# A change to a kernel

A Trainium2 kernel in raw Bass. Each change is traced through the code before it is run; then its result is given, and at the end why.

## The inputs

The reference program's inputs, by name, type and shape:

~~~text
L0_attn_data: float32 [2, 512, 512]
L0_attn_weight: float32 [512, 512]
L0_attn_mask: int32 [512, 512]
L0_ffn_w_gate: float32 [1376, 512]
L0_ffn_b_gate: float32 [1376]
L0_ffn_w_up: float32 [1376, 512]
L0_ffn_b_up: float32 [1376]
L0_ffn_w_down: float32 [512, 1376]
L0_ffn_b_down: float32 [512]
L1_attn_Wqkv: float32 [512, 384]
L1_attn_bqkv: float32 [384]
L1_attn_Wo: float32 [128, 512]
L1_attn_bo: float32 [512]
L1_ffn_w_gate: float32 [1376, 512]
L1_ffn_w_up: float32 [1376, 512]
L1_ffn_w_down: float32 [512, 1376]
~~~

## The kernel

This version passes the check below. Parts that the changes do not touch are left out, as marked.

~~~python
from contextlib import ExitStack
import concourse.bass as bass
from concourse import mybir
P = 128
D = 512
KC = D // P
SEQ = 512
TT = SEQ // P
NSTREAM = 2
INTER = 1376
NI = -(-INTER // P)
BLK = 32
EPS = 1e-5
QSCALE = 128.0
ATT_SCALE = 1.0 / float(P) ** 0.5
NPASS = 2 * NSTREAM
ALU = mybir.AluOpType
ACT = mybir.ActivationFunctionType
F32 = mybir.dt.float32
F32R = mybir.dt.float32r
BF16 = mybir.dt.bfloat16
I16 = mybir.dt.int16
I32 = mybir.dt.int32
AX = mybir.AxisListType.X
def build_two_layers(nc, x_in, w_mix, mask, ffn_gu, ffn_d, b_gate, b_up, b_down, w_qkv, b_qk, b_v,
                     w_o, b_o, identity, block_ones, out):
    with ExitStack() as ctx:
        def sb(name, shape, dt=F32):
            return ctx.enter_context(nc.sbuf_tensor(name, shape, dt))
        def sem(name):
            return ctx.enter_context(nc.semaphore(name))
# ... lines 32 to 42 left out
        g_hi = sb("g_hi", [P, 2, SEQ], F32R)
        g_lo = sb("g_lo", [P, 2, SEQ], F32R)
        z = sb("z", [P, TT, D])
        y = sb("y", [P, TT, D])
        mag = sb("mag", [P, SEQ])
        sgn = sb("sgn", [P, SEQ], BF16)
        rnd = sb("rnd", [P, SEQ], I16)
        over = sb("over", [P, SEQ], BF16)
        floor = sb("floor", [P, SEQ], BF16)
        signed = sb("signed", [P, SEQ], BF16)
        stage = sb("stage", [P, KC, D])
        maskb = sb("maskb", [P, KC, D], I32)
        wide_hi = sb("wide_hi", [P, KC, D], F32R)
        wide_lo = sb("wide_lo", [P, KC, D], F32R)
# ... lines 57 to 60 left out
        qkv = sb("qkv", [P, 3, SEQ])
        qkv_hi = sb("qkv_hi", [P, 3, SEQ], F32R)
        qkv_lo = sb("qkv_lo", [P, 3, SEQ], F32R)
        prob = sb("prob", [P, 2, SEQ])
        out_mag = y
        out_sgn = prob[:].rearrange("p a b -> p (a b)").bitcast(BF16).rearrange("p (t b) -> p t b", t=TT)
        ident = sb("ident", [P, P])
        ones_blk = sb("ones_blk", [P, P])
        blk_rows = sb("blk_rows", [P, KC * D // BLK])
# ... lines 70 to 76 left out
        stats = sb("stats", [P, 2, TT, 6])
        mv = sb("mv", [P, 2, TT, 2])
        var_eps = sb("var_eps", [P, 2, TT])
        rstd = sb("rstd", [P, 2, TT])
        neg_mr = sb("neg_mr", [P, TT])
        minus_half = sb("minus_half", [P, TT])
        row_max = sb("row_max", [P, 2])
        neg_max = sb("neg_max", [P, 2])
        row_sum = sb("row_sum", [P, 2])
        inv_sum = sb("inv_sum", [P, 2])
        acc = ctx.enter_context(nc.psum_tensor("acc", [P, TT, D], F32))
        ring = ctx.enter_context(nc.psum_tensor("ring", [P, 4, 512], F32))
        x_loaded = [sem(f"x_loaded{t}") for t in range(NSTREAM * TT)]
# ... lines 90 to 94 left out
        in_stats, in_aggr, in_var, in_rstd = map(sem, ["in_stats", "in_aggr", "in_var", "in_rstd"])
        y_ready, transposed, xT_hi_ready, xT_lo_ready = map(
            sem, ["y_ready", "transposed", "xT_hi_ready", "xT_lo_ready"])
        acc_ready, z_ready, mag_ready, sgn_ready, out_mag_ready, out_sgn_ready, out_stats, out_aggr, out_var, out_rstd, out_nmr, u_ready, x_updated = map(
            sem, ["acc_ready", "z_ready", "mag_ready", "sgn_ready", "out_mag_ready", "out_sgn_ready", "out_stats", "out_aggr", "out_var", "out_rstd",
                  "out_nmr", "u_ready", "x_updated"])
        blk_summed, blk_spread, keep_ready, mix_hi_ready, mix_lo_ready = map(
            sem, ["blk_summed", "blk_spread", "keep_ready", "mix_hi_ready", "mix_lo_ready"])
        masked = [sem(f"masked{k}") for k in range(KC)]
        wgu_hi_ready, wgu_lo_ready, wd_hi_ready, wd_lo_ready = map(
            sem, ["wgu_hi_ready", "wgu_lo_ready", "wd_hi_ready", "wd_lo_ready"])
        gate_ready, up_ready, down_done, silu_done, prod_ready, g_hi_ready, g_ready, trunc_step = map(
            sem, ["gate_ready", "up_ready", "down_done", "silu_done", "prod_ready", "g_hi_ready",
                  "g_ready", "trunc_step"])
# ... lines 109 to 111 left out
        scored, maxed, max_scaled, exp_done, sum_inverted, prob_ready = map(
            sem, ["scored", "maxed", "max_scaled", "exp_done", "sum_inverted", "prob_ready"])
        prob_transposed, pT_hi_ready, pT_lo_ready = map(
            sem, ["prob_transposed", "pT_hi_ready", "pT_lo_ready"])
        mixed, oT_hi_ready, oT_lo_ready = map(sem, ["mixed", "oT_hi_ready", "oT_lo_ready"])
        half_set = sem("half_set")
        def f32(ap):
            return ap.bitcast(F32)
        def pass_bank(p):
            return (2 * NI * p) % 4
        def bank(r):
            return ring[:, r % 4, :]
        def tok(t):
            return slice(t * P, (t + 1) * P)
        def wait_acc_free(eng, n, t):
            if 1 <= n <= 2:
                eng.wait_ge(u_ready, 4 * (n - 1) + t + 1)
            elif 3 <= n <= 6:
                eng.wait_ge(z_ready, 4 * (n - 3) + t + 1)
            elif n == 7:
                eng.wait_ge(out_mag_ready, t + 1)
        def mask_weights(eng, k):
            return eng.tensor_tensor(f32(maskb[:, k]).rearrange("p (b c) -> p b c", c=BLK),
                                     stage[:, k].rearrange("p (b c) -> p b c", c=BLK),
                                     keep[:, k].unsqueeze(2).broadcast_to([P, D // BLK, BLK]), ALU.mult)
        def wait_down(eng, p, i, off=0):
            if i == 1 and p > 0:
                eng.wait_ge(acc_ready, 4 * (p + 1 if p <= NSTREAM else p + 3) + TT)
            elif i >= 2 or p > 0:
                eng.wait_ge(down_done, off + ((NI - 1) * p + max(i - 1, 0)))
        n_out = [1, 2, 5, 6]
        n_in = [3, 4, 7, None]
        block = ctx.enter_context(nc.Block())
        @block.sync
        def _(sp):
# ... lines 147 to 184 left out
                for i in range(NI - 3, NI):
                    load(i)
            for t in range(NSTREAM * TT):
                sp.wait_ge(x_updated, 3 * NSTREAM * TT + t + 1)
                sp.dma_start(out[t], x[:, t]).then_inc(stored, 16)
            sp.wait_ge(stored, 16 * NSTREAM * TT)
        @block.gpsimd
        def _(pool):
            G = nc.gpsimd
            G.memset(minus_half[:], -0.5).then_inc(half_set, 1)
            pool.wait_ge(half_set, 1)
            def before(n):
                pool.wait_ge(in_var, n + 1)
                G.tensor_tensor(rstd[:, 0], var_eps[:, 0], minus_half[:], ALU.pow).then_inc(in_rstd, 1)
            def after(n):
                pool.wait_ge(out_var, n + 1)
                G.tensor_tensor(rstd[:, 1], var_eps[:, 1], minus_half[:], ALU.pow).then_inc(out_rstd, 1)
# ... lines 202 to 209 left out
            def tile(g, par, ahead=True):
                if ahead:
                    split_gu_lo(g + 2, par)
                split_d_lo(g, par)
            def ffn(p):
                g0, last = NI * p, p == NPASS - 1
                if not last:
                    after(n_out[p])
                for i in range(3):
                    tile(g0 + i, (g0 + i) % 2)
                    if i == 1 and not last:
                        before(n_in[p])
                if last:
                    after(n_out[p])
                if p == 0:
                    pool.wait_ge(attw_hi_ready, 1)
                    G.tensor_tensor(wqkv_lo[:].rearrange("p k m -> p (k m)"), stage[:, 0:3].rearrange("p a b -> p (a b)"),
                                    f32(wqkv_hi[:].rearrange("p k m -> p (k m)")), ALU.subtract).then_inc(attw_lo_ready, 1)
                    pool.wait_ge(attw_hi_ready, 2)
                    G.tensor_tensor(wo_lo[:], stage[:, 3], f32(wo_hi[:]), ALU.subtract).then_inc(attw_lo_ready, 1)
                with pool.Fori(0, (NI - 3) // 2 - last) as j:
                    for h in (3, 4):
                        tile(2 * j + (g0 + h), (g0 + h) % 2)
                if last:
                    for i in (NI - 2, NI - 1):
                        tile(g0 + i, (g0 + i) % 2, ahead=False)
            def attention(s):
                n = 3 + s
                after(n)
                for t in range(TT):
                    pool.wait_ge(u_ready, 4 * n + t + 1)
                    x_t = x[:, 4 * (n % 2) + t]
                    G.tensor_tensor(x_t, x_t, z[:, t], ALU.add).then_inc(x_updated, 1)
                before(n + 2)
            before(0)
            for k in range(KC // 2, KC):
                pool.wait_ge(keep_ready, 1)
                pool.wait_ge(mix_loaded, 16)
                mask_weights(G, k).then_inc(masked[k], 1)
            before(1)
            for g in range(2):
                split_gu_lo(g, g)
            after(0)
# ... lines 253 to 256 left out
            attention(1)
            ffn(2)
            ffn(3)
            for t in range(TT):
                pool.wait_ge(out_var, 8 + t)
                G.tensor_tensor(rstd[:, 1, t:t + 1], var_eps[:, 1, t:t + 1], minus_half[:, 0:1], ALU.pow).then_inc(out_rstd, 1)
        @block.scalar
        def _(act):
            def split_gu_hi(g, par):
                act.wait_ge(gu_loaded[par], (g // 2 + 1) * 16 if isinstance(g, int) else g * 8 + (16 - 8 * par))
                src = raw_gu[:, par].rearrange("p (a b) -> p a b", a=2)
                nc.scalar.copy(wgu_hi[:, par].rearrange("p a k m -> p a (k m)"), src).then_inc(wgu_hi_ready, 1)
            def split_d_hi(g, par):
                act.wait_ge(d_loaded[par], (g // 2 + 1) * 16 if isinstance(g, int) else g * 8 + (16 - 8 * par))
                nc.scalar.copy(wd_hi[:, par], raw_d[:, par]).then_inc(wd_hi_ready, 1)
            def xT_hi_tiles(n, r):
                s = n % 2
                for t in range(TT):
                    act.wait_ge(transposed, 4 * n + t + 1)
                    nc.scalar.copy(xT_hi[:, s, :, tok(t)],
                                   bank(r + t).rearrange("p (k m) -> p k m", k=KC)).then_inc(xT_hi_ready, 1)
            def normalise(n, tiles=range(TT)):
                for t in tiles:
                    act.wait_ge(out_nmr, n + 1 + (t if n == 7 else 0))
                    src = acc if n < 2 else z
                    if n < 2 and n > 0:
                        act.wait_ge(x_updated, 4 * (n - 1) + t + 1)
                    nc.scalar.activation(z[:, t], src[:, t], ACT.Identity, bias=neg_mr[:, t:t + 1],
                                         scale=rstd[:, 1, t:t + 1]).then_inc(u_ready, 1)
            def magnitudes(n, tiles=range(TT)):
                for t in tiles:
                    act.wait_ge(acc_ready, 4 * n + t + 1)
                    if n == 6:
                        act.wait_ge(transposed, 4 * 8)
                    else:
                        act.wait_ge(z_ready, 4 * (6 - 2) + t + 1)
                    nc.scalar.activation(out_sgn[:, t], acc[:, t], ACT.Sign).then_inc(out_sgn_ready, 1)
                    nc.scalar.activation(out_mag[:, t], acc[:, t], ACT.Abs, scale=QSCALE).then_inc(out_mag_ready, 1)
            def tile(p, i, par, b, first=False, ahead=True, j=None):
                layer, down_wait = p // NSTREAM, (p, i, 0 if j is None else 2 * j)
                g = NI * p + i
                if j is not None:
# ... lines 299 to 344 left out
            def attention(s):
# ... lines 346 to 353 left out
                def exp(t):
                    m = 4 * s + t
                    act.wait_ge(max_scaled, m + 1)
                    if m >= 2:
                        act.wait_ge(prob_transposed, m - 1)
                    nc.scalar.activation(prob[:, m % 2], acc[:, t], ACT.Exp, bias=neg_max[:, m % 2:m % 2 + 1],
                                         scale=ATT_SCALE, accum_out=row_sum[:, m % 2:m % 2 + 1]).then_inc(exp_done, 1)
                def pT_hi(t):
                    act.wait_ge(prob_transposed, 4 * s + t + 1)
                    nc.scalar.copy(wide_hi[:, :, tok(t)],
                                   bank(r + 3 + t).rearrange("p (k m) -> p k m", k=KC)).then_inc(pT_hi_ready, 1)
                def oT_hi(h):
                    act.wait_ge(mixed, 2 * s + h + 1)
                    c = slice(h * SEQ // 2, (h + 1) * SEQ // 2)
                    nc.scalar.copy(qkv_hi[:, 0, c], bank(r + 3)[:, c]).then_inc(oT_hi_ready, 1)
                normalise(3 + s, (0, 1))
                exp(0)
                exp(1)
                normalise(3 + s, (2, 3))
                pT_hi(0)
                exp(2)
                act.wait_ge(v_full, s + 1)
                nc.scalar.copy(qkv_hi[:, 2], qkv[:, 2]).then_inc(v_hi_ready, 1)
                pT_hi(1)
                exp(3)
                pT_hi(2)
                oT_hi(0)
                pT_hi(3)
                oT_hi(1)
                xT_hi_tiles(5 + s, r)
            xT_hi_tiles(0, 0)
            for k in range(KC):
                act.wait_ge(masked[k], 1)
                nc.scalar.copy(wide_hi[:, k], f32(maskb[:, k])).then_inc(mix_hi_ready, 1)
            xT_hi_tiles(1, 0)
            for g in range(2):
                split_gu_hi(g, g)
            normalise(0)
            xT_hi_tiles(2, 0)
            act.wait_ge(bias_loaded, 16 * 6)
            ffn(0)
            ffn(1)
# ... lines 396 to 402 left out
        def _(dve):
            V = nc.vector
            def stats_before(n):
                s = n % 2
                for t in range(TT):
                    if n < 2:
                        dve.wait_ge(x_loaded[4 * s + t], 16)
                    else:
                        dve.wait_ge(x_updated, 4 * (n - 2) + t + 1)
                    V.bn_stats(stats[:, 0, t], x[:, 4 * s + t]).then_inc(in_stats, 1)
                for t in range(TT):
                    dve.wait_ge(in_stats, 4 * n + t + 1)
                    V.bn_aggr(mv[:, 0, t], stats[:, 0, t]).then_inc(in_aggr, 1)
                dve.wait_ge(in_aggr, 4 * n + TT)
                V.tensor_scalar(var_eps[:, 0], mv[:, 0, :, 1], EPS, None, ALU.add).then_inc(in_var, 1)
            def scale_before(n):
                dve.wait_ge(in_rstd, n + 1)
                for t in range(TT):
                    if n >= 1:
                        dve.wait_ge(transposed, 4 * (n - 1) + t + 1)
                    V.tensor_scalar(y[:, t], x[:, 4 * (n % 2) + t], mv[:, 0, t, 0:1], rstd[:, 0, t:t + 1],
                                    ALU.subtract, ALU.mult).then_inc(y_ready, 1)
            def xT_low(n, r):
                s = n % 2
                for t in range(TT):
                    dve.wait_ge(xT_hi_ready, 4 * n + t + 1)
                    V.tensor_tensor(xT_lo[:, s, :, tok(t)], bank(r + t).rearrange("p (k m) -> p k m", k=KC),
                                    f32(xT_hi[:, s, :, tok(t)]), ALU.subtract).then_inc(xT_lo_ready, 1)
            def truncate(mag_ap, sgn_ap, dst, count, done, wait_sgn, dst_free=None):
                V.tensor_scalar(rnd[:], mag_ap, 128.0, None, ALU.min).then_inc(trunc_step, 1)
                dve.wait_ge(trunc_step, count + 1)
                V.tensor_tensor(over[:], mag_ap, rnd[:], ALU.is_lt).then_inc(trunc_step, 1)
                dve.wait_ge(trunc_step, count + 2)
                V.tensor_tensor(floor[:], rnd[:], over[:], ALU.subtract).then_inc(trunc_step, 1)
                dve.wait_ge(trunc_step, count + 3)
                wait_sgn()
                V.tensor_tensor(signed[:], floor[:], sgn_ap, ALU.mult).then_inc(trunc_step, 1)
                dve.wait_ge(trunc_step, count + 4)
                if dst_free is not None:
                    dst_free()
                V.tensor_scalar(dst, signed[:], 127.0, None, ALU.min).then_inc(done, 1)
            def truncate_result(n, t):
                dve.wait_ge(out_mag_ready, 4 * (n - 6) + t + 1)
                if n == 7:
                    dve.wait_ge(x_updated, 4 * 6 + t + 1)
                truncate(out_mag[:, t], out_sgn[:, t], z[:, t], trunc_count(n, t), z_ready,
                         lambda: dve.wait_ge(out_sgn_ready, 4 * (n - 6) + t + 1))
            def result_stats(n, t):
                if n >= 2:
                    dve.wait_ge(z_ready, 4 * (n - 2) + t + 1)
                    src = z
                else:
                    dve.wait_ge(acc_ready, 4 * n + t + 1)
                    src = acc
                V.bn_stats(stats[:, 1, t], src[:, t]).then_inc(out_stats, 1)
                return src
            def variances(n):
                for t in range(TT):
                    dve.wait_ge(out_stats, 4 * n + t + 1)
                    V.bn_aggr(mv[:, 1, t], stats[:, 1, t]).then_inc(out_aggr, 1)
                dve.wait_ge(out_aggr, 4 * n + TT)
# ... lines 464 to 472 left out
            def shift_after(n):
                dve.wait_ge(out_rstd, n + 1)
                V.scalar_tensor_tensor(out=neg_mr[:], in0=mv[:, 1, :, 0], scalar=-1.0, in1=rstd[:, 1],
                                       op0=ALU.mult, op1=ALU.mult).then_inc(out_nmr, 1)
            def shift_last(t):
                dve.wait_ge(out_rstd, 8 + t)
                V.scalar_tensor_tensor(out=neg_mr[:, t:t + 1], in0=mv[:, 1, t, 0:1], scalar=-1.0, in1=rstd[:, 1, t:t + 1],
                                       op0=ALU.mult, op1=ALU.mult).then_inc(out_nmr, 1)
            def residual(n, tiles=range(TT)):
                s = n % 2
                for t in tiles:
                    dve.wait_ge(u_ready, 4 * n + t + 1)
                    V.tensor_tensor(x[:, 4 * s + t], x[:, 4 * s + t], z[:, t], ALU.add).then_inc(x_updated, 1)
            def trunc_count(n, t):
                if n == 7:
                    return 4 * (2 * NI + TT + t)
                return 4 * (NI + t + (1 if t >= 2 else 0))
            def pass_trunc_count(p, i):
                if p == 2:
                    return 4 * i
                return 4 * (NI + i + (TT if i >= 1 else 2))
            def tile(p, i, par, b, first=False, truncs=0, j=None):
                layer, down_wait = p // NSTREAM, (p, i, 0 if j is None else 2 * j)
                g = NI * p + i
                if j is not None:
                    i, g = 2 * j + i, 2 * j + g
                dve.wait_ge(silu_done, g + 1)
                dve.wait_ge(up_ready, g + 1)
                if layer == 0:
                    if not first:
                        dve.wait_ge(g_ready, g - 1)
                    V.scalar_tensor_tensor(out=prod[:, par], in0=bank(b + 1), scalar=bu[:, bass.ds(i, 1)],
                                           in1=sil[:, par], op0=ALU.add, op1=ALU.mult).then_inc(prod_ready, 1)
                else:
                    dve.wait_ge(g_ready, g - 1)
                    V.tensor_tensor(prod[:, par], bank(b + 1), sil[:, par], ALU.mult).then_inc(prod_ready, 1)
                if layer == 0:
                    dve.wait_ge(g_hi_ready, g + 1)
                    V.tensor_tensor(g_lo[:, par], prod[:, par], f32(g_hi[:, par]), ALU.subtract).then_inc(g_ready, 1)
                else:
                    dve.wait_ge(mag_ready, g - (NSTREAM * NI - 1))
                    truncate(mag[:], sgn[:], g_hi[:, par], truncs, g_ready,
                             lambda: dve.wait_ge(sgn_ready, g - (NSTREAM * NI - 1)),
                             lambda: wait_down(dve, *down_wait))
            def ffn(p):
                g0, last = NI * p, p == NPASS - 1
                r0 = pass_bank(p)
                def one(i):
                    tile(p, i, (g0 + i) % 2, r0 + 2 * i, first=p == 0 and i < 2,
                         truncs=pass_trunc_count(p, i) if p >= 2 else 0)
                if last:
                    truncate_result(6, 0)
                    truncate_result(6, 1)
                    one(0)
                    truncate_result(6, 2)
                    truncate_result(6, 3)
                    one(1)
                    for t in range(TT):
                        result_stats(6, t)
# ... lines 532 to 553 left out
            def attention(s):
                r, c = pass_bank(2), 3 + s
                def softmax_max(t):
                    m = 4 * s + t
                    q = slice(m % 2, m % 2 + 1)
                    dve.wait_ge(scored, m + 1)
                    V.reduce_max(row_max[:, q], acc[:, t], AX).then_inc(maxed, 1)
                    dve.wait_ge(maxed, m + 1)
                    if m >= 2:
                        dve.wait_ge(exp_done, m - 1)
                    V.tensor_scalar(neg_max[:, q], row_max[:, q], -ATT_SCALE, None, ALU.mult).then_inc(max_scaled, 1)
                def softmax_scale(t):
                    m = 4 * s + t
                    q = slice(m % 2, m % 2 + 1)
                    dve.wait_ge(exp_done, m + 1)
                    V.reciprocal(inv_sum[:, q], row_sum[:, q]).then_inc(sum_inverted, 1)
                    dve.wait_ge(sum_inverted, m + 1)
                    V.tensor_scalar(prob[:, m % 2], prob[:, m % 2], inv_sum[:, q], None, ALU.mult).then_inc(prob_ready, 1)
                def pT_low(t):
                    dve.wait_ge(pT_hi_ready, 4 * s + t + 1)
                    V.tensor_tensor(wide_lo[:, :, tok(t)], bank(r + 3 + t).rearrange("p (k m) -> p k m", k=KC),
                                    f32(wide_hi[:, :, tok(t)]), ALU.subtract).then_inc(pT_lo_ready, 1)
                def oT_low(h):
                    dve.wait_ge(oT_hi_ready, 2 * s + h + 1)
                    q = slice(h * SEQ // 2, (h + 1) * SEQ // 2)
                    V.tensor_tensor(qkv_lo[:, 0, q], bank(r + 3)[:, q], f32(qkv_hi[:, 0, q]),
                                    ALU.subtract).then_inc(oT_lo_ready, 1)
# ... lines 581 to 585 left out
                softmax_max(0)
                softmax_max(1)
                softmax_scale(0)
                dve.wait_ge(v_prod, s + 1)
                V.tensor_tensor(qkv[:, 2].rearrange("p (t d) -> p t d", t=TT),
                                bank(r + 2).rearrange("p (t d) -> p t d", t=TT),
                                bv[:].unsqueeze(1).broadcast_to([P, TT, P]), ALU.add).then_inc(v_full, 1)
                softmax_max(2)
                softmax_scale(1)
                pT_low(0)
                softmax_max(3)
                softmax_scale(2)
                dve.wait_ge(v_hi_ready, s + 1)
                V.tensor_tensor(qkv_lo[:, 2], qkv[:, 2], f32(qkv_hi[:, 2]), ALU.subtract).then_inc(v_lo_ready, 1)
                pT_low(1)
                softmax_scale(3)
                pT_low(2)
                stats_before(c + 2)
                oT_low(0)
                pT_low(3)
                scale_before(c + 2)
                oT_low(1)
                xT_low(c + 2, r)
            stats_before(0)
            scale_before(0)
            dve.wait_ge(mask_loaded, 16)
            V.reduce_sum(blk_rows[:], maskb[:].rearrange("p k (b c) -> p (k b) c", c=BLK), AX).then_inc(blk_summed, 1)
            dve.wait_ge(blk_spread, 1)
            V.tensor_scalar(keep[:].rearrange("p k b -> p (k b)"), acc[:, 0, 0:KC * D // BLK], 0.0, None,
                            ALU.is_gt).then_inc(keep_ready, 1)
            dve.wait_ge(keep_ready, 1)
            dve.wait_ge(mix_loaded, 16)
            for k in range(KC // 2):
                mask_weights(V, k).then_inc(masked[k], 1)
            xT_low(0, 0)
            for k in range(KC):
                dve.wait_ge(mix_hi_ready, k + 1)
                V.tensor_tensor(wide_lo[:, k], f32(maskb[:, k]), f32(wide_hi[:, k]), ALU.subtract).then_inc(mix_lo_ready, 1)
            stats_before(1)
            scale_before(1)
            xT_low(1, 0)
# ... lines 627 to 636 left out
            attention(1)
            ffn(2)
            ffn(3)
            for t in range(TT):
                truncate_result(7, t)
                result_stats(7, t)
                dve.wait_ge(out_stats, 4 * 7 + t + 1)
                V.bn_aggr(mv[:, 1, t], stats[:, 1, t]).then_inc(out_aggr, 1)
                dve.wait_ge(out_aggr, 4 * 7 + t + 1)
                V.tensor_scalar(var_eps[:, 1, t:t + 1], mv[:, 1, t, 1:2], EPS, None, ALU.add).then_inc(out_var, 1)
                if t >= 1:
                    shift_last(t - 1)
                if t >= 2:
                    residual(7, (t - 2,))
            shift_last(TT - 1)
            residual(7, (TT - 2, TT - 1))
        @block.tensor
        def _(pe):
            def product(dst, w, m, start, stop):
                terms = [(a, b) for a, b in ((w[0], m[0]), (w[0], m[1]), (w[1], m[0])) if a is not None and b is not None]
                for q, (a, b) in enumerate(terms):
# ... lines 658 to 668 left out
            def linear(n, w_hi, w_lo, before_last=None):
                s = n % 2
                for k in range(KC):
                    if n == 0:
                        pe.wait_ge(mix_lo_ready, k + 1)
                    if k == KC - 1 and before_last is not None:
                        before_last()
                    for t in range(TT):
# ... lines 677 to 704 left out
            def ffn(p):
                s, g0, layer = p % NSTREAM, NI * p, p // NSTREAM
                n = (2 if layer == 0 else 6) + s
                r0 = pass_bank(p)
                def gu(i, j=0, used=True):
                    gate_up(s, 2 * j + (g0 + i) if not isinstance(j, int) else g0 + i, (g0 + i) % 2, r0 + 2 * i, used)
                def dn(i, j=0, **kw):
                    down(layer, n, 2 * j + (g0 + i) if not isinstance(j, int) else g0 + i, (g0 + i) % 2, **kw)
                pe.wait_ge(xT_lo_ready, 4 * n + TT)
                gu(0, used=False)
                gu(1, used=False)
                gu(2)
                dn(0, start=True)
                with pe.Fori(0, (NI - 3) // 2) as j:
                    for h in range(2):
                        gu(3 + h, j)
                        dn(1 + h, j)
                dn(NI - 2)
                if n_in[p] is not None:
                    def free(t):
                        g = g0 + NI - 2 + t // 2
                        pe.wait_ge(silu_done if t % 2 == 0 else prod_ready, g + 1)
                    transposes(n_in[p], r0 + 2 * NI, free)
                dn(NI - 1, stop=True)
            def attention(s):
# ... lines 730 to 735 left out
                def prob_transpose(t):
                    m = 4 * s + t
                    pe.wait_ge(prob_ready, m + 1)
                    for k in range(KC):
                        ins = nc.tensor.transpose(bank(r + 3 + t)[:, tok(k)], prob[:, m % 2, tok(k)], ident[:])
                    ins.then_inc(prob_transposed, 1)
                def mix(h):
                    q = slice(h * SEQ // 2, (h + 1) * SEQ // 2)
# ... lines 744 to 798 left out
def kernel(L0_attn_data, L0_attn_weight, L0_attn_mask, L0_ffn_w_gate, L0_ffn_b_gate, L0_ffn_w_up, L0_ffn_b_up,
# ... lines 800 to 838 left out
    args = [nc.dram_tensor(k, a.shape, mybir.dt.from_np(a.dtype), kind="ExternalInput").ap()
            for k, a in arrays.items()]
    args.append(nc.dram_tensor("out_dram", (NSTREAM * TT, P, D), F32, kind="ExternalOutput").ap())
# ... lines 842 to 845 left out
~~~

## The check

Each version is built for the chip and then run in the instruction-level simulator with its race detector on. The run must end, and the outputs must be finite and agree with the reference within bounds. A version can fail by a data race, a semaphore race, a deadlock, NaN or inf, wrong values, a read of memory that it has not written, or a refusal by the build. The simulator fills memory that was never written with NaN and refuses most reads of bytes that still belong to an earlier tile.

## Change 1, to the kernel above

~~~diff
--- before.py
+++ after.py
@@ -46,10 +46,10 @@
         y = sb("y", [P, TT, D])
         mag = sb("mag", [P, SEQ])
         sgn = sb("sgn", [P, SEQ], BF16)
-        rnd = sb("rnd", [P, SEQ], I16)
-        over = sb("over", [P, SEQ], BF16)
-        floor = sb("floor", [P, SEQ], BF16)
-        signed = sb("signed", [P, SEQ], BF16)
+        rnd = sb("rnd", [P, 2, SEQ], I16)
+        over = sb("over", [P, 2, SEQ], BF16)
+        floor = sb("floor", [P, 2, SEQ], BF16)
+        signed = sb("signed", [P, 2, SEQ], BF16)
         stage = sb("stage", [P, KC, D])
         maskb = sb("maskb", [P, KC, D], I32)
         wide_hi = sb("wide_hi", [P, KC, D], F32R)
@@ -61,9 +61,9 @@
         qkv = sb("qkv", [P, 3, SEQ])
         qkv_hi = sb("qkv_hi", [P, 3, SEQ], F32R)
         qkv_lo = sb("qkv_lo", [P, 3, SEQ], F32R)
-        prob = sb("prob", [P, 2, SEQ])
+        prob = sb("prob", [P, TT, SEQ])
         out_mag = y
-        out_sgn = prob[:].rearrange("p a b -> p (a b)").bitcast(BF16).rearrange("p (t b) -> p t b", t=TT)
+        out_sgn = prob[:].rearrange("p a b -> p (a b)").bitcast(BF16).rearrange("p (t b) -> p t b", t=TT)[:, :, 0:SEQ]
         ident = sb("ident", [P, P])
         ones_blk = sb("ones_blk", [P, P])
         blk_rows = sb("blk_rows", [P, KC * D // BLK])
@@ -79,11 +79,12 @@
         var_eps = sb("var_eps", [P, 2, TT])
         rstd = sb("rstd", [P, 2, TT])
         neg_mr = sb("neg_mr", [P, TT])
+        neg_mr0 = sb("neg_mr0", [P, TT])
         minus_half = sb("minus_half", [P, TT])
-        row_max = sb("row_max", [P, 2])
-        neg_max = sb("neg_max", [P, 2])
-        row_sum = sb("row_sum", [P, 2])
-        inv_sum = sb("inv_sum", [P, 2])
+        row_max = sb("row_max", [P, TT])
+        neg_max = sb("neg_max", [P, TT])
+        row_sum = sb("row_sum", [P, TT])
+        inv_sum = sb("inv_sum", [P, TT])
         acc = ctx.enter_context(nc.psum_tensor("acc", [P, TT, D], F32))
         ring = ctx.enter_context(nc.psum_tensor("ring", [P, 4, 512], F32))
         x_loaded = [sem(f"x_loaded{t}") for t in range(NSTREAM * TT)]
@@ -98,8 +99,9 @@
         acc_ready, z_ready, mag_ready, sgn_ready, out_mag_ready, out_sgn_ready, out_stats, out_aggr, out_var, out_rstd, out_nmr, u_ready, x_updated = map(
             sem, ["acc_ready", "z_ready", "mag_ready", "sgn_ready", "out_mag_ready", "out_sgn_ready", "out_stats", "out_aggr", "out_var", "out_rstd",
                   "out_nmr", "u_ready", "x_updated"])
-        blk_summed, blk_spread, keep_ready, mix_hi_ready, mix_lo_ready = map(
-            sem, ["blk_summed", "blk_spread", "keep_ready", "mix_hi_ready", "mix_lo_ready"])
+        blk_summed, blk_spread, keep_ready, mix_hi_ready = map(
+            sem, ["blk_summed", "blk_spread", "keep_ready", "mix_hi_ready"])
+        mix_lo_ready = [sem(f"mix_lo_ready{k}") for k in range(KC)]
         masked = [sem(f"masked{k}") for k in range(KC)]
         wgu_hi_ready, wgu_lo_ready, wd_hi_ready, wd_lo_ready = map(
             sem, ["wgu_hi_ready", "wgu_lo_ready", "wd_hi_ready", "wd_lo_ready"])
@@ -114,7 +116,7 @@
         prob_transposed, pT_hi_ready, pT_lo_ready = map(
             sem, ["prob_transposed", "pT_hi_ready", "pT_lo_ready"])
         mixed, oT_hi_ready, oT_lo_ready = map(sem, ["mixed", "oT_hi_ready", "oT_lo_ready"])
-        half_set = sem("half_set")
+        half_set, nmr0_ready, x_updated_last = map(sem, ["half_set", "nmr0_ready", "x_updated_last"])
         def f32(ap):
             return ap.bitcast(F32)
         def pass_bank(p):
@@ -124,12 +126,12 @@
         def tok(t):
             return slice(t * P, (t + 1) * P)
         def wait_acc_free(eng, n, t):
+            if 1 <= n <= 6:
+                eng.wait_ge(z_ready, 4 * (n - 1) + t + 1)
             if 1 <= n <= 2:
-                eng.wait_ge(u_ready, 4 * (n - 1) + t + 1)
-            elif 3 <= n <= 6:
-                eng.wait_ge(z_ready, 4 * (n - 3) + t + 1)
+                eng.wait_ge(out_stats, 4 * (n - 1) + t + 1)
             elif n == 7:
-                eng.wait_ge(out_mag_ready, t + 1)
+                eng.wait_ge(out_sgn_ready, t // 2 + 1)
         def mask_weights(eng, k):
             return eng.tensor_tensor(f32(maskb[:, k]).rearrange("p (b c) -> p b c", c=BLK),
                                      stage[:, k].rearrange("p (b c) -> p b c", c=BLK),
@@ -185,7 +187,10 @@
                 for i in range(NI - 3, NI):
                     load(i)
             for t in range(NSTREAM * TT):
-                sp.wait_ge(x_updated, 3 * NSTREAM * TT + t + 1)
+                if TT <= t < TT + 2:
+                    sp.wait_ge(x_updated_last, t - TT + 1)
+                else:
+                    sp.wait_ge(x_updated, 3 * NSTREAM * TT + t + 1 - (2 if t >= TT else 0))
                 sp.dma_start(out[t], x[:, t]).then_inc(stored, 16)
             sp.wait_ge(stored, 16 * NSTREAM * TT)
         @block.gpsimd
@@ -217,10 +222,10 @@
                     after(n_out[p])
                 for i in range(3):
                     tile(g0 + i, (g0 + i) % 2)
-                    if i == 1 and not last:
-                        before(n_in[p])
                 if last:
                     after(n_out[p])
+                else:
+                    before(n_in[p])
                 if p == 0:
                     pool.wait_ge(attw_hi_ready, 1)
                     G.tensor_tensor(wqkv_lo[:].rearrange("p k m -> p (k m)"), stage[:, 0:3].rearrange("p a b -> p (a b)"),
@@ -246,6 +251,9 @@
                 pool.wait_ge(keep_ready, 1)
                 pool.wait_ge(mix_loaded, 16)
                 mask_weights(G, k).then_inc(masked[k], 1)
+            for k in range(KC // 2, KC):
+                pool.wait_ge(mix_hi_ready, k + 1)
+                G.tensor_tensor(wide_lo[:, k], f32(maskb[:, k]), f32(wide_hi[:, k]), ALU.subtract).then_inc(mix_lo_ready[k], 1)
             before(1)
             for g in range(2):
                 split_gu_lo(g, g)
@@ -257,9 +265,13 @@
             attention(1)
             ffn(2)
             ffn(3)
-            for t in range(TT):
-                pool.wait_ge(out_var, 8 + t)
-                G.tensor_tensor(rstd[:, 1, t:t + 1], var_eps[:, 1, t:t + 1], minus_half[:, 0:1], ALU.pow).then_inc(out_rstd, 1)
+            for h in range(2):
+                pool.wait_ge(out_var, 8 + h)
+                q = slice(2 * h, 2 * h + 2)
+                G.tensor_tensor(rstd[:, 1, q], var_eps[:, 1, q], minus_half[:, q], ALU.pow).then_inc(out_rstd, 1)
+            for t in range(2):
+                pool.wait_ge(u_ready, 4 * 7 + t + 1)
+                G.tensor_tensor(x[:, TT + t], x[:, TT + t], z[:, t], ALU.add).then_inc(x_updated_last, 1)
         @block.scalar
         def _(act):
             def split_gu_hi(g, par):
@@ -269,29 +281,33 @@
             def split_d_hi(g, par):
                 act.wait_ge(d_loaded[par], (g // 2 + 1) * 16 if isinstance(g, int) else g * 8 + (16 - 8 * par))
                 nc.scalar.copy(wd_hi[:, par], raw_d[:, par]).then_inc(wd_hi_ready, 1)
-            def xT_hi_tiles(n, r):
+            def xT_hi_tiles(n, r, tiles=range(TT)):
                 s = n % 2
-                for t in range(TT):
+                for t in tiles:
                     act.wait_ge(transposed, 4 * n + t + 1)
                     nc.scalar.copy(xT_hi[:, s, :, tok(t)],
                                    bank(r + t).rearrange("p (k m) -> p k m", k=KC)).then_inc(xT_hi_ready, 1)
+            def copy_result(n):
+                for t in range(TT):
+                    act.wait_ge(acc_ready, 4 * n + t + 1)
+                    if n >= 1:
+                        act.wait_ge(x_updated, 4 * (n - 1) + t + 1)
+                    nc.scalar.copy(z[:, t], acc[:, t]).then_inc(z_ready, 1)
             def normalise(n, tiles=range(TT)):
                 for t in tiles:
-                    act.wait_ge(out_nmr, n + 1 + (t if n == 7 else 0))
-                    src = acc if n < 2 else z
-                    if n < 2 and n > 0:
-                        act.wait_ge(x_updated, 4 * (n - 1) + t + 1)
-                    nc.scalar.activation(z[:, t], src[:, t], ACT.Identity, bias=neg_mr[:, t:t + 1],
+                    act.wait_ge(out_nmr, n + 1 + (t // 2 if n == 7 else 0))
+                    nc.scalar.activation(z[:, t], z[:, t], ACT.Identity, bias=neg_mr[:, t:t + 1],
                                          scale=rstd[:, 1, t:t + 1]).then_inc(u_ready, 1)
-            def magnitudes(n, tiles=range(TT)):
-                for t in tiles:
-                    act.wait_ge(acc_ready, 4 * n + t + 1)
+            def magnitudes(n):
+                for h in range(2):
+                    q = slice(2 * h, 2 * h + 2)
+                    act.wait_ge(acc_ready, 4 * n + 2 * h + 2)
                     if n == 6:
                         act.wait_ge(transposed, 4 * 8)
                     else:
-                        act.wait_ge(z_ready, 4 * (6 - 2) + t + 1)
-                    nc.scalar.activation(out_sgn[:, t], acc[:, t], ACT.Sign).then_inc(out_sgn_ready, 1)
-                    nc.scalar.activation(out_mag[:, t], acc[:, t], ACT.Abs, scale=QSCALE).then_inc(out_mag_ready, 1)
+                        act.wait_ge(z_ready, 4 * 6 + 2 * h + 2)
+                    nc.scalar.activation(out_mag[:, q], acc[:, q], ACT.Abs, scale=QSCALE).then_inc(out_mag_ready, 1)
+                    nc.scalar.activation(out_sgn[:, q], acc[:, q], ACT.Sign).then_inc(out_sgn_ready, 1)
             def tile(p, i, par, b, first=False, ahead=True, j=None):
                 layer, down_wait = p // NSTREAM, (p, i, 0 if j is None else 2 * j)
                 g = NI * p + i
@@ -354,10 +370,10 @@
                 def exp(t):
                     m = 4 * s + t
                     act.wait_ge(max_scaled, m + 1)
-                    if m >= 2:
-                        act.wait_ge(prob_transposed, m - 1)
-                    nc.scalar.activation(prob[:, m % 2], acc[:, t], ACT.Exp, bias=neg_max[:, m % 2:m % 2 + 1],
-                                         scale=ATT_SCALE, accum_out=row_sum[:, m % 2:m % 2 + 1]).then_inc(exp_done, 1)
+                    if s:
+                        act.wait_ge(prob_transposed, m - TT + 1)
+                    nc.scalar.activation(prob[:, t], acc[:, t], ACT.Exp, bias=neg_max[:, t:t + 1],
+                                         scale=ATT_SCALE, accum_out=row_sum[:, t:t + 1]).then_inc(exp_done, 1)
                 def pT_hi(t):
                     act.wait_ge(prob_transposed, 4 * s + t + 1)
                     nc.scalar.copy(wide_hi[:, :, tok(t)],
@@ -369,26 +385,32 @@
                 normalise(3 + s, (0, 1))
                 exp(0)
                 exp(1)
-                normalise(3 + s, (2, 3))
+                exp(2)
+                exp(3)
                 pT_hi(0)
-                exp(2)
                 act.wait_ge(v_full, s + 1)
                 nc.scalar.copy(qkv_hi[:, 2], qkv[:, 2]).then_inc(v_hi_ready, 1)
                 pT_hi(1)
-                exp(3)
+                normalise(3 + s, (2, 3))
                 pT_hi(2)
                 oT_hi(0)
                 pT_hi(3)
                 oT_hi(1)
                 xT_hi_tiles(5 + s, r)
-            xT_hi_tiles(0, 0)
+            act.wait_ge(nmr0_ready, 1)
+            for t in range(TT):
+                nc.scalar.activation(y[:, t], x[:, t], ACT.Identity, bias=neg_mr0[:, t:t + 1],
+                                     scale=rstd[:, 0, t:t + 1]).then_inc(y_ready, 1)
             for k in range(KC):
+                xT_hi_tiles(0, 0, (k,))
                 act.wait_ge(masked[k], 1)
                 nc.scalar.copy(wide_hi[:, k], f32(maskb[:, k])).then_inc(mix_hi_ready, 1)
             xT_hi_tiles(1, 0)
+            copy_result(0)
             for g in range(2):
                 split_gu_hi(g, g)
             normalise(0)
+            copy_result(1)
             xT_hi_tiles(2, 0)
             act.wait_ge(bias_loaded, 16 * 6)
             ffn(0)
@@ -422,40 +444,37 @@
                         dve.wait_ge(transposed, 4 * (n - 1) + t + 1)
                     V.tensor_scalar(y[:, t], x[:, 4 * (n % 2) + t], mv[:, 0, t, 0:1], rstd[:, 0, t:t + 1],
                                     ALU.subtract, ALU.mult).then_inc(y_ready, 1)
-            def xT_low(n, r):
+            def xT_low(n, r, tiles=range(TT)):
                 s = n % 2
-                for t in range(TT):
+                for t in tiles:
                     dve.wait_ge(xT_hi_ready, 4 * n + t + 1)
                     V.tensor_tensor(xT_lo[:, s, :, tok(t)], bank(r + t).rearrange("p (k m) -> p k m", k=KC),
                                     f32(xT_hi[:, s, :, tok(t)]), ALU.subtract).then_inc(xT_lo_ready, 1)
-            def truncate(mag_ap, sgn_ap, dst, count, done, wait_sgn, dst_free=None):
-                V.tensor_scalar(rnd[:], mag_ap, 128.0, None, ALU.min).then_inc(trunc_step, 1)
+            def truncate(mag_ap, sgn_ap, dst, u, count, done, wait_sgn, dst_free):
+                V.tensor_scalar(rnd[:, u], mag_ap, 128.0, None, ALU.min).then_inc(trunc_step, 1)
                 dve.wait_ge(trunc_step, count + 1)
-                V.tensor_tensor(over[:], mag_ap, rnd[:], ALU.is_lt).then_inc(trunc_step, 1)
+                V.tensor_tensor(over[:, u], mag_ap, rnd[:, u], ALU.is_lt).then_inc(trunc_step, 1)
                 dve.wait_ge(trunc_step, count + 2)
-                V.tensor_tensor(floor[:], rnd[:], over[:], ALU.subtract).then_inc(trunc_step, 1)
+                V.tensor_tensor(floor[:, u], rnd[:, u], over[:, u], ALU.subtract).then_inc(trunc_step, 1)
                 dve.wait_ge(trunc_step, count + 3)
                 wait_sgn()
-                V.tensor_tensor(signed[:], floor[:], sgn_ap, ALU.mult).then_inc(trunc_step, 1)
+                V.tensor_tensor(signed[:, u], floor[:, u], sgn_ap, ALU.mult).then_inc(trunc_step, 1)
                 dve.wait_ge(trunc_step, count + 4)
-                if dst_free is not None:
-                    dst_free()
-                V.tensor_scalar(dst, signed[:], 127.0, None, ALU.min).then_inc(done, 1)
-            def truncate_result(n, t):
-                dve.wait_ge(out_mag_ready, 4 * (n - 6) + t + 1)
-                if n == 7:
-                    dve.wait_ge(x_updated, 4 * 6 + t + 1)
-                truncate(out_mag[:, t], out_sgn[:, t], z[:, t], trunc_count(n, t), z_ready,
-                         lambda: dve.wait_ge(out_sgn_ready, 4 * (n - 6) + t + 1))
+                dst_free()
+                V.tensor_scalar(dst, signed[:, u], 127.0, None, ALU.min).then_inc(*done)
+            def truncate_result(n, h):
+                q = slice(2 * h, 2 * h + 2)
+                m = 2 * (n - 6) + h + 1
+                def z_free():
+                    if n == 7:
+                        dve.wait_ge(x_updated, 4 * 6 + 2 * h + 2)
+                dve.wait_ge(out_mag_ready, m)
+                truncate(out_mag[:, q], out_sgn[:, q], z[:, q], slice(0, 2), trunc_count(n, h), (z_ready, 2),
+                         lambda: dve.wait_ge(out_sgn_ready, m), z_free)
             def result_stats(n, t):
-                if n >= 2:
-                    dve.wait_ge(z_ready, 4 * (n - 2) + t + 1)
-                    src = z
-                else:
-                    dve.wait_ge(acc_ready, 4 * n + t + 1)
-                    src = acc
+                src = z if n >= 2 else acc
+                dve.wait_ge(*((z_ready if n >= 2 else acc_ready), 4 * n + t + 1))
                 V.bn_stats(stats[:, 1, t], src[:, t]).then_inc(out_stats, 1)
-                return src
             def variances(n):
                 for t in range(TT):
                     dve.wait_ge(out_stats, 4 * n + t + 1)
@@ -474,23 +493,15 @@
                 dve.wait_ge(out_rstd, n + 1)
                 V.scalar_tensor_tensor(out=neg_mr[:], in0=mv[:, 1, :, 0], scalar=-1.0, in1=rstd[:, 1],
                                        op0=ALU.mult, op1=ALU.mult).then_inc(out_nmr, 1)
-            def shift_last(t):
-                dve.wait_ge(out_rstd, 8 + t)
-                V.scalar_tensor_tensor(out=neg_mr[:, t:t + 1], in0=mv[:, 1, t, 0:1], scalar=-1.0, in1=rstd[:, 1, t:t + 1],
-                                       op0=ALU.mult, op1=ALU.mult).then_inc(out_nmr, 1)
             def residual(n, tiles=range(TT)):
                 s = n % 2
                 for t in tiles:
                     dve.wait_ge(u_ready, 4 * n + t + 1)
                     V.tensor_tensor(x[:, 4 * s + t], x[:, 4 * s + t], z[:, t], ALU.add).then_inc(x_updated, 1)
-            def trunc_count(n, t):
-                if n == 7:
-                    return 4 * (2 * NI + TT + t)
-                return 4 * (NI + t + (1 if t >= 2 else 0))
+            def trunc_count(n, h):
+                return 4 * (2 * NI + 2 + h) if n == 7 else 4 * (NI + 2 * h)
             def pass_trunc_count(p, i):
-                if p == 2:
-                    return 4 * i
-                return 4 * (NI + i + (TT if i >= 1 else 2))
+                return 4 * i if p == 2 else 4 * (NI + i + (2 if i >= 1 else 1))
             def tile(p, i, par, b, first=False, truncs=0, j=None):
                 layer, down_wait = p // NSTREAM, (p, i, 0 if j is None else 2 * j)
                 g = NI * p + i
@@ -511,7 +522,7 @@
                     V.tensor_tensor(g_lo[:, par], prod[:, par], f32(g_hi[:, par]), ALU.subtract).then_inc(g_ready, 1)
                 else:
                     dve.wait_ge(mag_ready, g - (NSTREAM * NI - 1))
-                    truncate(mag[:], sgn[:], g_hi[:, par], truncs, g_ready,
+                    truncate(mag[:], sgn[:], g_hi[:, par], 0, truncs, (g_ready, 1),
                              lambda: dve.wait_ge(sgn_ready, g - (NSTREAM * NI - 1)),
                              lambda: wait_down(dve, *down_wait))
             def ffn(p):
@@ -522,10 +533,8 @@
                          truncs=pass_trunc_count(p, i) if p >= 2 else 0)
                 if last:
                     truncate_result(6, 0)
+                    one(0)
                     truncate_result(6, 1)
-                    one(0)
-                    truncate_result(6, 2)
-                    truncate_result(6, 3)
                     one(1)
                     for t in range(TT):
                         result_stats(6, t)
@@ -555,20 +564,18 @@
                 r, c = pass_bank(2), 3 + s
                 def softmax_max(t):
                     m = 4 * s + t
-                    q = slice(m % 2, m % 2 + 1)
+                    q = slice(t, t + 1)
                     dve.wait_ge(scored, m + 1)
                     V.reduce_max(row_max[:, q], acc[:, t], AX).then_inc(maxed, 1)
                     dve.wait_ge(maxed, m + 1)
-                    if m >= 2:
-                        dve.wait_ge(exp_done, m - 1)
                     V.tensor_scalar(neg_max[:, q], row_max[:, q], -ATT_SCALE, None, ALU.mult).then_inc(max_scaled, 1)
                 def softmax_scale(t):
                     m = 4 * s + t
-                    q = slice(m % 2, m % 2 + 1)
+                    q = slice(t, t + 1)
                     dve.wait_ge(exp_done, m + 1)
                     V.reciprocal(inv_sum[:, q], row_sum[:, q]).then_inc(sum_inverted, 1)
                     dve.wait_ge(sum_inverted, m + 1)
-                    V.tensor_scalar(prob[:, m % 2], prob[:, m % 2], inv_sum[:, q], None, ALU.mult).then_inc(prob_ready, 1)
+                    V.tensor_scalar(prob[:, t], prob[:, t], inv_sum[:, q], None, ALU.mult).then_inc(prob_ready, 1)
                 def pT_low(t):
                     dve.wait_ge(pT_hi_ready, 4 * s + t + 1)
                     V.tensor_tensor(wide_lo[:, :, tok(t)], bank(r + 3 + t).rearrange("p (k m) -> p k m", k=KC),
@@ -586,19 +593,19 @@
                 softmax_max(0)
                 softmax_max(1)
                 softmax_scale(0)
+                softmax_max(2)
+                softmax_scale(1)
+                softmax_max(3)
+                softmax_scale(2)
                 dve.wait_ge(v_prod, s + 1)
                 V.tensor_tensor(qkv[:, 2].rearrange("p (t d) -> p t d", t=TT),
                                 bank(r + 2).rearrange("p (t d) -> p t d", t=TT),
                                 bv[:].unsqueeze(1).broadcast_to([P, TT, P]), ALU.add).then_inc(v_full, 1)
-                softmax_max(2)
-                softmax_scale(1)
+                softmax_scale(3)
                 pT_low(0)
-                softmax_max(3)
-                softmax_scale(2)
                 dve.wait_ge(v_hi_ready, s + 1)
                 V.tensor_tensor(qkv_lo[:, 2], qkv[:, 2], f32(qkv_hi[:, 2]), ALU.subtract).then_inc(v_lo_ready, 1)
                 pT_low(1)
-                softmax_scale(3)
                 pT_low(2)
                 stats_before(c + 2)
                 oT_low(0)
@@ -607,7 +614,9 @@
                 oT_low(1)
                 xT_low(c + 2, r)
             stats_before(0)
-            scale_before(0)
+            dve.wait_ge(in_rstd, 1)
+            V.scalar_tensor_tensor(out=neg_mr0[:], in0=mv[:, 0, :, 0], scalar=-1.0, in1=rstd[:, 0],
+                                   op0=ALU.mult, op1=ALU.mult).then_inc(nmr0_ready, 1)
             dve.wait_ge(mask_loaded, 16)
             V.reduce_sum(blk_rows[:], maskb[:].rearrange("p k (b c) -> p (k b) c", c=BLK), AX).then_inc(blk_summed, 1)
             dve.wait_ge(blk_spread, 1)
@@ -617,10 +626,12 @@
             dve.wait_ge(mix_loaded, 16)
             for k in range(KC // 2):
                 mask_weights(V, k).then_inc(masked[k], 1)
-            xT_low(0, 0)
-            for k in range(KC):
+            xT_low(0, 0, (0,))
+            for k in range(KC // 2):
                 dve.wait_ge(mix_hi_ready, k + 1)
-                V.tensor_tensor(wide_lo[:, k], f32(maskb[:, k]), f32(wide_hi[:, k]), ALU.subtract).then_inc(mix_lo_ready, 1)
+                V.tensor_tensor(wide_lo[:, k], f32(maskb[:, k]), f32(wide_hi[:, k]), ALU.subtract).then_inc(mix_lo_ready[k], 1)
+                xT_low(0, 0, (k + 1,))
+            xT_low(0, 0, (3,))
             stats_before(1)
             scale_before(1)
             xT_low(1, 0)
@@ -637,19 +648,25 @@
             attention(1)
             ffn(2)
             ffn(3)
-            for t in range(TT):
-                truncate_result(7, t)
-                result_stats(7, t)
-                dve.wait_ge(out_stats, 4 * 7 + t + 1)
-                V.bn_aggr(mv[:, 1, t], stats[:, 1, t]).then_inc(out_aggr, 1)
-                dve.wait_ge(out_aggr, 4 * 7 + t + 1)
-                V.tensor_scalar(var_eps[:, 1, t:t + 1], mv[:, 1, t, 1:2], EPS, None, ALU.add).then_inc(out_var, 1)
-                if t >= 1:
-                    shift_last(t - 1)
-                if t >= 2:
-                    residual(7, (t - 2,))
-            shift_last(TT - 1)
-            residual(7, (TT - 2, TT - 1))
+            def shift_last(h):
+                q = slice(2 * h, 2 * h + 2)
+                dve.wait_ge(out_rstd, 8 + h)
+                V.scalar_tensor_tensor(out=neg_mr[:, q], in0=mv[:, 1, q, 0], scalar=-1.0, in1=rstd[:, 1, q],
+                                       op0=ALU.mult, op1=ALU.mult).then_inc(out_nmr, 1)
+            for h in range(2):
+                truncate_result(7, h)
+                if h == 1:
+                    shift_last(0)
+                for t in (2 * h, 2 * h + 1):
+                    result_stats(7, t)
+                for t in (2 * h, 2 * h + 1):
+                    dve.wait_ge(out_stats, 4 * 7 + t + 1)
+                    V.bn_aggr(mv[:, 1, t], stats[:, 1, t]).then_inc(out_aggr, 1)
+                dve.wait_ge(out_aggr, 4 * 7 + 2 * h + 2)
+                V.tensor_scalar(var_eps[:, 1, 2 * h:2 * h + 2], mv[:, 1, 2 * h:2 * h + 2, 1], EPS, None,
+                                ALU.add).then_inc(out_var, 1)
+            shift_last(1)
+            residual(7, (2, 3))
         @block.tensor
         def _(pe):
             def product(dst, w, m, start, stop):
@@ -670,7 +687,7 @@
                 s = n % 2
                 for k in range(KC):
                     if n == 0:
-                        pe.wait_ge(mix_lo_ready, k + 1)
+                        pe.wait_ge(mix_lo_ready[k], 1)
                     if k == KC - 1 and before_last is not None:
                         before_last()
                     for t in range(TT):
@@ -737,7 +754,7 @@
                     m = 4 * s + t
                     pe.wait_ge(prob_ready, m + 1)
                     for k in range(KC):
-                        ins = nc.tensor.transpose(bank(r + 3 + t)[:, tok(k)], prob[:, m % 2, tok(k)], ident[:])
+                        ins = nc.tensor.transpose(bank(r + 3 + t)[:, tok(k)], prob[:, t, tok(k)], ident[:])
                     ins.then_inc(prob_transposed, 1)
                 def mix(h):
                     q = slice(h * SEQ // 2, (h + 1) * SEQ // 2)
~~~

### Trace

1. Hunks in order.
- `rnd`, `over`, `floor`, `signed` grow to [P, 2, SEQ].
- `prob` grows to [P, 4, SEQ]; `out_sgn` becomes a strided bf16 view of it.
- New `neg_mr0`; the softmax scalars grow to [P, 4].
- `mix_lo_ready` becomes four semaphores; new `nmr0_ready`, `x_updated_last`.
- `wait_acc_free`: `z_ready` rebased, `out_stats` added for n = 1, 2, `out_sgn_ready` for n = 7.
- SP store waits are split over two semaphores.
- Pool: `before` moves after tile 2; it takes `wide_lo` k = 2, 3, paired final `rstd`, and the residual of x tiles 4, 5.
- ACT: new `copy_result` (`acc` to `z`, increments `z_ready`); `normalise` always reads `z`; `magnitudes` works in pairs.
- ACT attention: slot t, reordered; ACT makes `y` for n = 0; `copy_result(0)` and `(1)` are inserted.
- DVE: `truncate` takes a slot and an increment; `result_stats` and truncation counts are rebased.
- DVE softmax: slot t, `exp_done` wait dropped, reordered; prologue and tail rewritten.
- PE: `mix_lo_ready[k]`, `prob[:, t]`.

2. Space. Growth is 4 × 1 KiB plus 4 KiB for `prob`, about 8 KiB per partition. Several allocations are left out, so the total cannot be formed.

3. Operands. `out_sgn` is 4096 bf16 viewed as [4, 1024] and cut to 512, so `out_sgn[:, q]` matches `acc[:, q]` at [P, 2, 512]. The new Pool instructions touch SBUF only. `then_inc(z_ready, 2)` is new on a compute engine. The Trainium skill, "Trainium Kernel Development and Optimization", says compute semaphores step by 1. Whether the builder refuses 2 is not in the printed lines, so this stays an open build risk.

4. Prologue `y`. ACT waits `nmr0_ready` ≥ 1, which DVE raises after `in_rstd` ≥ 1, so `neg_mr0` and `rstd[:, 0]` are written first. Can `before(1)` overwrite `rstd[:, 0]` early? It waits `in_var` ≥ 2. That increment follows `xT_low(0, 0, (3,))`, which needs `xT_hi_ready` 4, hence `transposed` 4. The link from `transposed` back to `y_ready` lies in `transposes`, which is left out.

5. `wide_lo`. ACT runs xT 0, mask 0, xT 1, mask 1, xT 2, mask 2, xT 3, mask 3. DVE needs `xT_hi_ready` 1, `mix_hi_ready` 1, xT 2, mix 2, xT 3, xT 4, which is the order ACT supplies. Pool waits `mix_hi_ready` 3 and 4, both behind `masked[k]`. Each `mix_lo_ready[k]` has one incrementer. No cycle appears.

6. `copy_result(0)` against `result_stats(0, t)`. ACT executes `act.wait_ge(acc_ready, 4 * n + t + 1)` and then `nc.scalar.copy(z[:, t], acc[:, t])`. DVE, for n < 2, waits on the same `acc_ready` value and runs `bn_stats` on `acc[:, t]`. For t = 0 both wait for 1, and for t = 3 both wait for 4. `acc[:, t]` is 512 fp32, one whole bank on all quadrants. Does anything order the two reads? `copy_result` does not wait on `out_stats`, and `result_stats` waits on `z_ready` only for n ≥ 2. The old ACT read of `acc` sat behind `out_nmr`, which followed the statistics. The Trainium skill, "PSUM — Partial Sum Buffer", states that two engines on one bank and quadrant collide, reads against reads included. Finding: an unordered ScalarE and VectorE pair on one bank.

7. `normalise(0)` now reads `z[:, t]`. The writer is `copy_result(0)` on the same engine, whose completion is signalled on `z_ready` 1 to 4. The only wait in `normalise` is `out_nmr` ≥ 1. Its chain through the statistics is `out_rstd` 1, `out_var` 1, `out_aggr` 4, `out_stats`, `acc_ready`. `z_ready` is absent, because the statistics come from `acc`. The two `split_gu_hi` calls between them wait only on `gu_loaded`. The Trainium skill, "VectorE: DVE Perf Modes", notes that a same-engine read after write is treated as needing a semaphore, and that a ScalarE result was read stale without one. It also says one intervening op removed the stale read on DVE, but that is no semaphore order. Finding: no wait on `z_ready` covers the ACT write and read of `z`; the remaining DVE prologue lines are left out, so whether another chain does stays open.

8. `z_ready` rebase. ACT gives 1 to 8, n = 2 to 5 give 9 to 24 (`evacuate`, left out), and the pairs give 26, 28, 30, 32. `wait_acc_free(1, t)` waits for t + 1 on both `z_ready` and `out_stats`, so PE stays off `acc` until both readers finish. For n = 6 it waits 21 to 24. `magnitudes(7)` waits 26 and 28, the ends of `truncate_result(6, h)`. `result_stats(6, 0)` waits 25 and is met at 26. For n = 7, `Sign` is now the later read of `acc`, and `out_sgn_ready` ≥ t // 2 + 1 follows it. `copy_result(1)` waits `x_updated` t + 1 before overwriting `z`.

9. Truncation counts with NI = 11. Pass 2 ends at 44. `trunc_count(6, 0)` = 44, `one(0)` = 48, `trunc_count(6, 1)` = 52, `one(1)` = 56, `one(10)` = 92, `trunc_count(7, 0)` = 96 and `(7, 1)` = 100. Each call adds four, so the sequence is unbroken.

10. Softmax. The dropped `exp_done` wait protected `neg_max`. With s = 1, `softmax_max(t)` overwrites slot t, and `softmax_scale(t)` of s = 0 already waited `exp_done` ≥ t + 1 on DVE. `exp` at m = 4 waits `prob_transposed` ≥ 1 and at m = 7 waits ≥ 4, which frees `prob[:, t]` and, through `prob_ready`, `row_sum`. `prob_transpose(3)` writes bank r + 6 = r + 2, the V bank, and `softmax_scale(3)` is still placed after the `v_full` add. The PE order of scores is left out, so a cycle from the reordering cannot be traced. The same holds for the moved `before(n_in[p])`.

11. Tail. `out_var` reaches 8 and 9, Pool raises `out_rstd` to 8 and 9, and `out_nmr` reaches 8 and 9, matching `n + 1 + t // 2`. `shift_last(0)` follows `z_free` with `x_updated` ≥ 28, so `normalise(6)` has finished with `neg_mr`. SP waits 25 to 28 for t = 0 to 3, `x_updated_last` 1 and 2 for t = 4, 5, and 29, 30 for t = 6, 7, which `residual(7, (2, 3))` supplies. All waits are reachable.

12. Weighing. Counts, shapes and tail close. One gap remains in the prologue and exists on every schedule, since it is a missing wait. It is the unordered ACT and DVE access to the `acc` bank at n = 0 (step 6); the ACT write and read of `z` in `normalise(0)` (step 7) stays a doubt. A build refusal over space or the increment of 2 would come earlier but cannot be shown from the printed lines. The forecast is a data race.

Verdict before the run: it fails with a data race (chance of passing: 17 in 100).

### Result

The version failed with a data race.

~~~text
PsumBankConflict: PSUM bank conflict (core 0): DVE READ(acc) and the earlier Activation READ(acc) both use PSUM bank 0, partitions 0-31, and nothing orders them: the earlier instruction is Activation instruction #17 and engine DVE is only synchronized with Activation instructions through #16.
Prior Instruction I-635 : ACT TensorCopy wait:S[acc_ready]>=1 out=[dt.float32@z_set:[[2048, 128], [1, 512]]] in=[dt.float32@acc_set:[[2048, 128], [1, 512]]]  update:S[z_ready]++1
Current Instruction I-1360 : DVE BNStats wait:S[acc_ready]>=1 out=[dt.float32@stats_set+24:[[48, 128], [1, 6]]] in=[dt.float32@acc_set:[[2048, 128], [1, 512]]]  update:S[out_stats]++1
~~~

## Trying a fix

Step 6 found this fault: I-635 is `copy_result(0)` at t = 0 and I-1360 is `result_stats(0, 0)`, both waiting `acc_ready` >= 1 and reading bank 0. Reading `z` behind `z_ready` closes it.

~~~diff
--- before.py
+++ after.py
@@ -473,7 +473,6 @@
                          lambda: dve.wait_ge(out_sgn_ready, m), z_free)
             def result_stats(n, t):
-                src = z if n >= 2 else acc
-                dve.wait_ge(*((z_ready if n >= 2 else acc_ready), 4 * n + t + 1))
-                V.bn_stats(stats[:, 1, t], src[:, t]).then_inc(out_stats, 1)
+                dve.wait_ge(z_ready, 4 * n + t + 1)
+                V.bn_stats(stats[:, 1, t], z[:, t]).then_inc(out_stats, 1)
             def variances(n):
                 for t in range(TT):
~~~

`copy_result` gives `z_ready` 1 to 8, so the statistics read an fp32 copy and only ACT reads `acc` at n = 0 and 1. `out_nmr` then follows `z_ready`, which orders `normalise(0)`. The new risk is a deadlock if `result_stats(1, t)` precedes `residual(0)` in the left-out DVE lines, since `copy_result(1)` waits for `x_updated`; `stats_before(2)` makes an early `residual(0)` likely. A hidden fault in the reordered attention weighs less. Chance of passing: 77 in 100.

The patched version passed the check.

The pass confirms that reading `z` behind `z_ready` removes the conflict and, in the simulator, that the feared deadlock at n = 1 does not arise; the patched version was not run on a chip. The forecast's order for `residual(0)` was a guess at left-out lines. This is a cure. The statistics of a tile can no longer overlap the ACT copy of that same tile; they may still overlap the copy of a later tile. The `out_stats` wait in `wait_acc_free` no longer guards a read of `acc` and could go.

## Why change 1 failed

The rule comes from the message and from the PSUM page cited in step 6: two engines may not use one bank and quadrant at once, even when both read. In the original kernel, ACT's read of `acc` in `normalise` waited on `out_nmr`, downstream of the statistics.

By that page, overlapping reads on a chip raise `PSUM_COLLISION` and mostly return wrong data. One semaphore value releases both reads, so they can overlap (not run on a chip).

The trace in hindsight. Step 6 decided the case.

The kernel built and ran, which settles step 2's space doubt and step 3's doubt over `then_inc(z_ready, 2)` for the builder. The patched version keeps the reordered attention and the moved `before`, so step 10's possible cycles did not arise in the simulator. Step 7's doubt on `z` was not run by itself; with the repair `out_nmr` follows `z_ready`.

Steps 4, 7, 8 and 10 rested partly on left-out lines: `transposes`, the rest of the DVE prologue, the lines that raise `z_ready` for n = 2 to 5 and the PE order of scores.

To carry over. When a change adds a PSUM access on a second engine or moves one earlier, list every TensorE, ScalarE and VectorE access to that bank and quadrant, reads included, and find the chain of semaphore waits that orders those on different engines. Waiting on the same producer count orders neither reader against the other.
